# A change to a kernel

A Trainium2 kernel in raw Bass. Each change is traced through the code before it is run; then its result is given, and at the end why.

## The inputs

From the reference program:

~~~python
kernel_name = 'mk_xattn_ffn_d1_seqx_r4_a789c2'
~~~

The reference program's inputs, by name, type and shape:

~~~text
x: float32 [4, 512, 256]
ctx_1024: float32 [4, 512, 256]
L0_xattn_Wq: float32 [256, 256]
L0_xattn_bq: float32 [256]
L0_xattn_Wo: float32 [256, 256]
L0_xattn_bo: float32 [256]
L0_ffn_gate_w: float32 [8, 256]
L0_ffn_gate_b: float32 [8]
L0_ffn_w1: float32 [8, 256, 352]
L0_ffn_b1: float32 [8, 352]
L0_ffn_w3: float32 [8, 256, 352]
L0_ffn_b3: float32 [8, 352]
L0_ffn_w2: float32 [8, 352, 256]
L0_ffn_b2: float32 [8, 256]
L0_ffn_sw1: float32 [256, 352]
L0_ffn_sb1: float32 [352]
L0_ffn_sw3: float32 [256, 352]
L0_ffn_sb3: float32 [352]
L0_ffn_sw2: float32 [352, 256]
L0_ffn_sb2: float32 [256]
~~~

## The kernel

This version passes the check below. Parts that the changes do not touch are left out, as marked.

~~~python
from contextlib import ExitStack
import concourse.bass as bass
from concourse import mybir
ALU = mybir.AluOpType
ACT = mybir.ActivationFunctionType
AX_X = mybir.AxisListType.X
F32 = mybir.dt.float32
BF16 = mybir.dt.bfloat16
I32 = mybir.dt.int32
# ... lines 10 to 15 stand in the diff
    T = B * S
    NT = T // P
    TB = S // P
    DK = 16
    H = D // DK
    GH = 4
    NG = H // GH
    KC = D // P
    E, _, F = w1.shape
    FC = -(-F // P)
    FL = F - (FC - 1) * P
    MAX_BLOCKS = (T * TOP_K + E * (P - 1)) // P
    REG = T + P
    SPARE = E * REG
    SPARE_BLOCKS = MAX_BLOCKS - T * TOP_K // P
    assert S == 512 and D == 256 and H == 16 and FL % 32 == 0 and FL < P
    SCALE = float(DK) ** -0.5
    x_v = x.rearrange("b (j p) d -> b p j d", p=P)
    ctx_v = ctx_in.rearrange("b (j p) d -> b p j d", p=P)
    out_v = out.rearrange("b (j p) d -> (b j) p d", p=P)
    q_dram = nc.dram_tensor("q_parts", (B, 3 * NG, DK, GH * S), BF16).ap()
    k_dram = nc.dram_tensor("k_parts", (B, 3 * NG, DK, GH * S), BF16).ap()
    xs_dram = nc.dram_tensor("slot_rows", (SPARE + SPARE_BLOCKS * P, D), F32).ap()
    os_dram = nc.dram_tensor("block_results", (MAX_BLOCKS * P, D), F32).ap()
    with ExitStack() as stack:
        def sb(name, shape, dt=F32):
            return stack.enter_context(nc.sbuf_tensor(name, shape, dt))
        def sem(name):
            return stack.enter_context(nc.semaphore(name))
        xres = sb("xres", [P, NT, D])
        xn = sb("xn", [P, NT, D])
        wq_sb = sb("wq_sb", [P, KC, D])
        bq_sb = sb("bq_sb", [P, KC])
        bqs_sb = sb("bqs_sb", [P, KC])
# ... lines 50 to 62 stand in the diff
        rsum = sb("rsum", [P, S // 32])
        nmax = sb("nmax", [P, 2, GH * TB])
        mparts = sb("mparts", [P, 2, GH * TB], BF16)
        mT = sb("mT", [2 * GH * TB, P], BF16)
        sw13_sb = sb("sw13_sb", [P, KC, 2 * F])
        sw2_sb = sb("sw2_sb", [P, FC, D])
        sb13_sb = sb("sb13_sb", [P, FC, 2])
        gw_sb = sb("gw_sb", [P, KC, E])
        gb_sb = sb("gb_sb", [P, E])
        W13_N, W2_N, B13_N = E * KC * 2 * F, E * FC * D, E * 2 * F
        QK_N, V_N, PR_N, VG_N = NG * GH * S // 2, NT * D, 8 * S, 2 * TB * GH * 32
        arena = sb("arena", [P, max(W13_N + W2_N + B13_N, 2 * QK_N + V_N + PR_N + VG_N)])
# ... lines 75 to 80 stand in the diff
        o += PR_N
        v_grp = arena[:, o:o + VG_N].rearrange("p (r j h d) -> p r j h d", r=2, j=TB, h=GH)
        w13_sb = arena[:, 0:W13_N].rearrange("p (e k f) -> p e k f", e=E, k=KC)
        w2_sb = arena[:, W13_N:W13_N + W2_N].rearrange("p (e c d) -> p e c d", e=E, c=FC)
        b13_sb = arena[:, W13_N + W2_N:W13_N + W2_N + B13_N].rearrange("p (e f) -> p e f", e=E)
        PB = [("cst", 2 * TB * D), ("xT", KC * S), ("cT", KC * S), ("kf", KC * S), ("qf", KC * S),
              ("qparts", 3 * KC * S // 2), ("kparts", 3 * KC * S // 2)]
        FB = [("x2T", KC * T), ("sa", 2 * S), ("sz", 2 * S), ("shT", FC * S),
              ("xb", 2 * D), ("eo", 2 * D)]
        EB = [("xbT", 2 * D), ("ez", 2 * F), ("eh", 2 * F), ("ehT", 2 * FC * P)]
        assert sum(n for _, n in EB) <= KC * (T - S)
        work = sb("work", [P, max(sum(n for _, n in PB), sum(n for _, n in FB))])
        def carve(parts):
            at, got = 0, {}
            for name, n in parts:
                got[name] = work[:, at:at + n]
                at += n
            return got
        pb, fb, eb = carve(PB), carve(FB), carve(EB)
        cst = pb["cst"].rearrange("p (r j d) -> p r j d", r=2, j=TB)
        xT = pb["xT"].rearrange("p (k s) -> p k s", k=KC)
        cT = pb["cT"].rearrange("p (k s) -> p k s", k=KC)
        kf = pb["kf"].rearrange("p (k s) -> p k s", k=KC)
        qf = pb["qf"].rearrange("p (k s) -> p k s", k=KC)
        qparts = pb["qparts"].bitcast(BF16).rearrange("p (t k s) -> p t k s", t=3, k=KC)
        kparts = pb["kparts"].bitcast(BF16).rearrange("p (t k s) -> p t k s", t=3, k=KC)
# ... lines 107 to 153 left out
        ps = stack.enter_context(nc.psum_tensor("ps", [P, 8, 512], F32))
# ... lines 155 to 162 left out
        s_x = [sem(f"s_x{b}") for b in range(B)]
        s_c = [sem(f"s_c{r}") for r in range(2)]
        s_dve = sem("s_dve")
        s_act = sem("s_act")
        s_pool = sem("s_pool")
        s_ln = sem("s_ln")
        s_var = sem("s_var")
        s_y0 = sem("s_y0")
        s_xn = sem("s_xn")
        s_cTp = sem("s_cTp")
        s_xTp = sem("s_xTp")
        s_cT = sem("s_cT")
        s_xT = sem("s_xT")
        s_kp = sem("s_kp")
        s_qp = sem("s_qp")
        s_kf = sem("s_kf")
# ... lines 179 to 184 stand in the diff
        s_qd = sem("s_qd")
        s_st = [sem(f"s_st{g}") for g in range(NG)]
        s_mrow = [sem(f"s_mrow{g}") for g in range(NG)]
        s_ones = sem("s_ones")
        s_rp = sem("s_rp")
        s_rc = sem("s_rc")
        s_mp = sem("s_mp")
        s_mT = sem("s_mT")
        s_s2 = sem("s_s2")
        s_exp = sem("s_exp")
        s_pv = sem("s_pv")
        s_pvc = sem("s_pvc")
        s_vg = sem("s_vg")
        s_norm = sem("s_norm")
        s_gTp = sem("s_gTp")
        s_gT = sem("s_gT")
# ... lines 201 to 234 left out
        def loop(eng, lo, hi, body):
            with eng.Fori(lo, hi) as i:
                body(i)
# ... lines 238 to 241 left out
        SR = 7 * DK
# ... lines 243 to 257 left out
        def kinds(b, g):
            first, last = isinstance(b, int) and b == 0, isinstance(b, int) and b == B - 1
            return not first, not (last and g >= NG - 2), not (last and g == NG - 1)
        def batch_units(b):
            at, offs = 0, []
            for g in range(NG):
                offs.append(at)
                at += len(step_units(g, *kinds(b, g)))
            return offs, at
# ... lines 267 to 271 left out
        def _(sp):
# ... lines 273 to 275 left out
            def load(b, r, n):
                if n:
                    sp.wait_ge(s_cTp, 2 * (b - 1))
                sp.dma_start(cst[:, r, :, :], ctx_v[b]).then_inc(s_c[r], 16)
            sp.sem_inc(s_kd, 16)
# ... lines 281 to 283 left out
            for b in range(B):
                if b < 2:
                    load(b, b, 0)
                sp.dma_start(xres[:, TB * b:TB * b + TB, :], x_v[b]).then_inc(s_x[b], 16)
# ... lines 288 to 304 left out
            def parts_out(b, par, r):
                for ready, parts, dram, s in ((s_ks, kparts, k_dram, s_kd), (s_qs, qparts, q_dram, s_qd)):
# ... lines 307 to 309 left out
            def stacks(b, g):
                qd, kd = (dram[b].rearrange("(t g) d s -> g t d s", g=NG)[g] for dram in (q_dram, k_dram))
                for part in range(2):
                    rows = slice(3 * DK * part, 3 * DK * (part + 1))
                    sp.dma_start(q_st[rows, g, :, :].rearrange("p h s -> p (h s)"),
                                 qd[part:part + 1].to_broadcast([3, DK, GH * S])).then_inc(s_st[g], 16)
                    sp.dma_start(k_st[rows, g, :, :].rearrange("p h s -> p (h s)"), kd).then_inc(s_st[g], 16)
                rows = slice(6 * DK, 7 * DK)
                sp.dma_start(q_st[rows, g, :, :].rearrange("p h s -> p (h s)"), qd[2]).then_inc(s_st[g], 16)
                sp.dma_start(k_st[rows, g, :, :].rearrange("p h s -> p (h s)"), kd[0]).then_inc(s_st[g], 16)
            parts_out(0, 0, 0)
            load(2, 0, 1)
            sp.wait_ge(s_ones, 3)
            sp.wait_ge(s_kd, 32)
# ... lines 324 to 330 left out
            sp.wait_ge(s_kd, 16 * (B + 1))
# ... lines 332 to 338 left out
            def steps(b):
                _, _, _ = kinds(b, 0)
                last = isinstance(b, int) and b == B - 1
                for g in range(NG):
                    i = NG * b + g
                    if not (last and g == NG - 1):
                        mrow(b if g < NG - 1 else b + 1, (g + 1) % NG, i + 1)
                    if not last:
# ... lines 347 to 349 left out
            loop(sp, 1, B - 1, steps)
# ... lines 351 to 368 left out
            def rows_in(n, par, at):
                sp.wait_ge(s_xbp, n + 1)
                sp.dma_start(xb[:, par, :], xs_dram[bass.ds(at, P), :]).then_inc(s_xb[par], 16)
# ... lines 372 to 390 left out
            for j in range(NT):
                sp.wait_ge(s_fin, j + 1)
                sp.dma_start(out_v[j], xres[:, j, :]).then_inc(s_out, 16)
            sp.wait_ge(s_out, 16 * NT)
        @block.gpsimd
        def _(pool):
            chain = [0]
            def link(ins):
                chain[0] += 1
                ins.then_inc(s_pool, 1)
                pool.wait_ge(s_pool, chain[0])
# ... lines 402 to 404 left out
            link(pool.memset(ident[:, :], 0.0))
            link(pool.memset(ident_b[:, :], 0.0))
            link(pool.memset(tri[:, :], 1.0))
            for m in (ident, ident_b):
                pool.affine_select(out=m[:, :], in_=m[:, :], compare_op=ALU.not_equal, fill=1.0, base=0,
                                   pattern=[[-1, P]], channel_multiplier=1).then_inc(s_const, 1)
            pool.affine_select(out=tri[:, :], in_=tri[:, :], compare_op=ALU.is_gt, fill=0.0, base=0,
                               pattern=[[1, P]], channel_multiplier=-1).then_inc(s_const, 1)
            pool.memset(ones_b[:, :], 1.0).then_inc(s_const, 1)
            pool.iota(iota_e[:, :], [[1, E]], base=-E, channel_multiplier=0,
                      allow_small_or_imprecise_dtypes=True).then_inc(s_const, 1)
            pool.iota(iota_n[:, :], [[1, MAX_BLOCKS]], base=0, channel_multiplier=0,
                      allow_small_or_imprecise_dtypes=True).then_inc(s_const, 1)
            pool.iota(iota_c[:, :], [[P, NT]], base=0, channel_multiplier=0,
                      allow_small_or_imprecise_dtypes=True).then_inc(s_const, 1)
            pool.iota(iota_r[:, :], [[REG, E]], base=0, channel_multiplier=0,
                      allow_small_or_imprecise_dtypes=True).then_inc(s_const, 1)
            link(pool.memset(tB[:, :, :], 0.0))
# ... lines 423 to 438 stand in the diff
            def v_group(b, g):
                i = NG * b + g
                if i >= 2:
                    pool.wait_ge(s_pv, TB * (i - 1) + 2)
                pool.tensor_copy(v_grp[:, g % 2, :, :, 0:DK],
                                 v_all[:, TB * b:TB * b + TB, g, :, :].rearrange("p j d h -> p j h d")).then_inc(s_vg, 1)
            pool.wait_ge(s_v, 2 + 2 * B)
            for i in range(NG * B):
                v_group(i // NG, i % NG)
            for part, tiles in enumerate(((0, NT - TB), (NT - TB, NT))):
                pool.wait_ge(s_slots, part + 1)
                for j in range(*tiles):
                    for k in range(TOP_K):
                        pool.indirect_dma_start(
                            out=xs_dram, out_offset=bass.IndirectOffsetOnAxis(ap=slot[:, k, j:j + 1], axis=0),
                            in_=xn[:, j, :], in_offset=None).then_inc(s_scat, 16)
            pool.wait_ge(s_place, 1)
            pool.wait_ge(s_os[0], 16 * ((MAX_BLOCKS + 1) // 2) + 16)
            pool.wait_ge(s_os[1], 16 * (MAX_BLOCKS // 2) + 16)
            for j in range(NT):
                if j >= 4:
                    pool.wait_ge(s_fin, j - 3)
                for k in range(TOP_K):
                    pool.indirect_dma_start(
                        out=gath[:, j % 4, k, :], out_offset=None, in_=os_dram,
                        in_offset=bass.IndirectOffsetOnAxis(ap=place[:, k, j:j + 1], axis=0)).then_inc(s_g[j % 4], 16)
        @block.scalar
        def _(act):
            for s, n in ((s_cT, 2), (s_xT, 2), (s_kf, 2), (s_qf, 2), (s_exp, 2), (s_gT, 2),
                         (s_xbe, 1), (s_h, 2), (s_hT, 1)):
# ... lines 469 to 502 stand in the diff
                    for q in range(2):
                        act.wait_ge(s_s2, 2 * TB * i + 2 * t + q + 1)
                        r = 4 * (t % 2) + 2 * q
                        act.activation(probs[:, r:r + 2, :], ps[:, BS2 + 2 * q:BS2 + 2 * q + 2, :],
                                       ACT.Exp).then_inc(s_exp, 1)
            act.wait_ge(s_v, 2 + 2 * B)
            for i in range(NG):
                exps(i)
            def exps_and_guess(b):
# ... lines 512 to 518 stand in the diff
                    act.wait_ge(s_gTp, 2 * b + c + 1)
                    act.activation(x2T[:, b, c, :], ps[:, bank + c, :], ACT.Copy).then_inc(s_gT, 1)
            def exp_logits(part, lo, hi):
                act.wait_ge(s_lsh, part + 1)
                act.activation(lex[:, lo:hi, :], lsh[:, lo:hi, :], ACT.Exp).then_inc(s_lex, 1)
            def sh_first(b, c):
                rows = P if c < FC - 1 else FL
                act.wait_ge(s_up1, FC * b + c + 1)
                act.activation(sh_a[0:rows, c % 2, :], ps[0:rows, 2 * (c % 2), :], ACT.Identity,
                               bias=sb13_sb[0:rows, c, 0:1]).then_inc(s_a1, 1)
            def sh_silu(b, c):
                rows = P if c < FC - 1 else FL
                act.wait_ge(s_z1, FC * b + c + 1)
                if c == 0:
                    act.wait_ge(s_dn1, 4 * b + 4)
                act.activation(sh_hT[0:rows, c, :], sh_z[0:rows, c % 2, :], ACT.Silu).then_inc(s_h1, 1)
            def shared(b):
                sh_first(b, 0)
                sh_first(b, 1)
                sh_silu(b, 0)
                sh_first(b, 2)
                sh_silu(b, 1)
# ... lines 541 to 547 stand in the diff
            sh_first(0, 0)
            x2T_evac(B - 1, 4)
            sh_first(0, 1)
            sh_silu(0, 0)
            sh_first(0, 2)
            sh_silu(0, 1)
            sh_silu(0, 2)
            exp_logits(1, NT - TB, NT)
            for b in range(1, B - 1):
                shared(b)
            def x_evac(n, par):
                act.wait_ge(s_xbp, n + 3)
                act.wait_ge(s_up, n + 1)
                act.activation(xbT[:, par, :, :], ps[:, 0, 0:D].rearrange("p (k s) -> p k s", k=KC),
                               ACT.Copy).then_inc(s_xbe, 1)
            def h_make(n, par):
# ... lines 564 to 573 left out
            x_evac(1, 1)
            h_make(0, 0)
            def blocks(n, par, r):
                h_evac(n, par)
                x_evac(n + 2, par)
                h_make(n + 1, 1 - par)
            NP = (MAX_BLOCKS - 2) // 2 * 2
            pairs(act, NP, blocks)
            for n in range(NP, MAX_BLOCKS):
                h_evac(n, n % 2)
                if n + 2 < MAX_BLOCKS:
                    x_evac(n + 2, n % 2)
                if n + 1 < MAX_BLOCKS:
                    h_make(n + 1, 1 - n % 2)
            shared(B - 1)
        @block.vector
# ... lines 590 to 639 stand in the diff
                                    ps[:, 2 + half, :]).then_inc(s_v, 1)
                c0 = 3 * b
                dve.wait_ge(s_qf, 2 * b + 4)
                dve.wait_ge(s_qd, 16 * (b + 1))
# ... lines 644 to 649 stand in the diff
                dve.tensor_tensor(qparts[:, 2, :, :], qf[:, :, :], qparts[:, 1, :, :], ALU.subtract).then_inc(s_qs, 1)
            loop(dve, 0, B, project)
            at[0] += 3 * B
            STEP = GH * TB + 1 + 3
            A0 = at[0]
            def scores_tile(n, bank, u, par):
                dve.wait_ge(s_rp, n + 1)
                dve.tensor_reduce(nmax[:, par, u:u + 1], ps[:, BR + bank, :], AX_X, ALU.max, negate=True).then_inc(s_rc, 1)
            def max_parts(n, par, last_unit, c0):
                dve.wait_ge(s_rc, 3 + last_unit + 1)
                dve.wait_ge(s_rp, last_unit + 1)
                dve.tensor_copy(mparts[:, 0, :], nmax[:, par, :]).then_inc(s_dve, 1)
                dve.wait_ge(s_dve, c0 + 1)
                dve.tensor_tensor(mparts[:, 1, :], nmax[:, par, :], mparts[:, 0, :], ALU.subtract).then_inc(s_mp, 1)
            def max_rows(n, bank, after):
                dve.wait_ge(s_rp, n + 1)
# ... lines 666 to 671 left out
            def outputs_rsum(i, c0):
                dve.wait_ge(s_pvc, i + 2)
                dve.reciprocal(rsum[:, :], tA[:, :, DK]).then_inc(s_dve, 1)
            def outputs_scale(i, c0):
                dve.wait_ge(s_dve, c0 + 1)
                dve.tensor_tensor(tB[:, :, 0:DK], tA[:, :, 0:DK],
                                  rsum[:, :].rearrange("p (a b) -> p a b", b=1).to_broadcast([P, S // 32, DK]),
                                  ALU.mult).then_inc(s_dve, 1)
            def outputs_back(i, g, c0):
                dve.wait_ge(s_dve, c0 + 2)
                dve.transpose(aT[:, g, :], tB[:, :, :].rearrange("p a b -> p (a b)")).then_inc(s_norm, 1)
            def normalise(i, g, c0):
                outputs_copy(i)
                outputs_rsum(i, c0)
                outputs_scale(i, c0)
                outputs_back(i, g, c0)
            def x_one(n, bank, tile, k):
                dve.wait_ge(s_rp, n + 1)
                dve.tensor_tensor(xres[:, tile, :], ps[:, BR + bank, 0:D], xres[:, tile, :], ALU.add).then_inc(s_rc, 1)
# ... lines 691 to 703 left out
            def steps(b):
                offs, total = batch_units(b)
                rb = ring_base(b)
                for g in range(NG):
                    i = NG * b + g
                    with_wo, with_s1, with_m = kinds(b, g)
                    units = step_units(g, with_wo, with_s1, with_m)
                    c0 = A1 + 3 * i - 2 if with_m else A1 + 3 * i - 3
                    first_step = isinstance(i, int) and i == 0
                    if not first_step and not with_s1:
                        normalise(i - 1, (g - 1) % NG, c0)
                    for k, (kind, u) in enumerate(units):
                        n = rb + offs[g] + k
                        bank = bank_of(b, offs[g] + k)
                        if kind == "s1":
                            if u == 0:
                                dve.wait_ge(s_mp, i + 1)
# ... lines 721 to 727 stand in the diff
                            if u == 5 and not first_step:
                                outputs_rsum(i - 1, c0)
                            if u == 6 and not first_step:
                                outputs_scale(i - 1, c0)
                            if u == 7 and not first_step:
# ... lines 733 to 747 stand in the diff
                            dve.sem_inc(s_rc, 1)
# ... lines 749 to 756 stand in the diff
            steps(0)
            loop(dve, 1, B - 1, steps)
            steps(B - 1)
            normalise(NG * B - 1, NG - 1, A1 + 3 * (NG * B) - 4)
            for j in range(TB):
# ... lines 762 to 768 stand in the diff
                dve.tensor_copy(lg[:, TB * lo:TB * hi, :],
                                ps[:, bank, 0:TB * E * (hi - lo)].rearrange("p (j e) -> p j e", e=E)).then_inc(s_gl, 1)
            def sh_product(b, c):
                n = FC * b + c
                rows = P if c < FC - 1 else FL
                dve.wait_ge(s_a1, n + 1)
                if n >= 2:
                    dve.wait_ge(s_h1, n - 1)
                dve.scalar_tensor_tensor(sh_z[0:rows, c % 2, :], ps[0:rows, 2 * (c % 2) + 1, :],
                                         sb13_sb[0:rows, c, 1:2], sh_a[0:rows, c % 2, :],
                                         ALU.add, ALU.mult).then_inc(s_z1, 1)
            def sh_add(b, half):
                tile = TB * b + 2 * half
                dve.wait_ge(s_dn1, 4 * b + 2 * half + 6)
                dve.tensor_tensor(xres[:, tile:tile + 2, :],
                                  ps[:, 6 + half, :].rearrange("p (j d) -> p j d", j=2),
                                  xres[:, tile:tile + 2, :], ALU.add).then_inc(s_y1, 1)
            def link(ins):
                c[0] += 1
                ins.then_inc(s_dve, 1)
# ... lines 789 to 793 left out
            def choose(part, lo, hi):
                n, js = hi - lo, slice(lo, hi)
                link(dve.reduce_max(rt1[:, js], lg[:, js, :], axis=AX_X))
                dve.tensor_tensor(lsh[:, js, :], lg[:, js, :], over_e(rt1[:, js], n), ALU.subtract).then_inc(s_lsh, 1)
                dve.wait_ge(s_lex, part + 1)
                link(dve.reduce_sum(rt1[:, js], lex[:, js, :], axis=AX_X))
                link(dve.reciprocal(rt2[:, js], rt1[:, js]))
                link(dve.tensor_tensor(sco[:, js, :], lex[:, js, :], over_e(rt2[:, js], n), ALU.mult))
                link(dve.tensor_tensor(bia[:, js, :], sco[:, js, :], over_j(gb_sb[:, :], n), ALU.add))
                for k in range(TOP_K):
                    link(dve.reduce_max(rt1[:, js], bia[:, js, :], axis=AX_X))
                    link(dve.tensor_tensor(cand[:, js, :], bia[:, js, :], over_e(rt1[:, js], n), ALU.is_equal))
                    link(dve.tensor_tensor(cand[:, js, :], cand[:, js, :], over_j(iota_e[:, :], n), ALU.mult))
                    link(dve.tensor_reduce(rt2[:, js], cand[:, js, :], AX_X, ALU.min))
                    link(dve.tensor_tensor(oneh[:, k, js, :], over_j(iota_e[:, :], n), over_e(rt2[:, js], n), ALU.is_equal))
                    if k + 1 < TOP_K:
                        link(dve.scalar_tensor_tensor(bia[:, js, :], oneh[:, k, js, :], -3.0e38, bia[:, js, :],
                                                      ALU.mult, ALU.add))
                dve.tensor_tensor(selb[:, js, :], oneh[:, 0, js, :], oneh[:, 1, js, :], ALU.add).then_inc(s_sel, 1)
            def weights(lo, hi):
                js = slice(lo, hi)
                for k in range(TOP_K):
                    link(dve.tensor_tensor(cand[:, js, :], sco[:, js, :], oneh[:, k, js, :], ALU.mult))
                    link(dve.reduce_sum(rw[:, k, js], cand[:, js, :], axis=AX_X))
            def places():
                link(dve.scalar_tensor_tensor(shift[:, :], bend[:, 0:E], float(P), iota_r[:, :], ALU.mult, ALU.subtract))
                link(dve.tensor_tensor(cand[:, :, :], cnt[:, 0, :, :], cum[:, 0:NT, :], ALU.add))
                link(dve.tensor_tensor(cand[:, :, :], cand[:, :, :], over_j(shift[:, :], NT), ALU.add))
                for k in range(TOP_K):
                    link(dve.tensor_tensor(lsh[:, :, :], cand[:, :, :], oneh[:, k, :, :], ALU.mult))
                    link(dve.reduce_sum(slotf[:, k, :], lsh[:, :, :], axis=AX_X))
                dve.tensor_copy(place[:, :, :], slotf[:, :, :]).then_inc(s_place, 1)
            def take_counts(part, lo, hi):
                dve.wait_ge(s_cnt, part + 1)
                n = hi - lo
                dve.tensor_copy(cnt[:, :, lo:hi, :], ps[:, 7, 0:2 * n * E].rearrange(
                    "p (a j e) -> p a j e", a=2, j=n)).then_inc(s_cntc, 1)
                dve.wait_ge(s_cntc, part + 1)
            def slots(lo, hi):
                js = slice(lo, hi)
                for j in range(lo, hi):
                    link(dve.tensor_tensor(cum[:, j + 1, :], cnt[:, 1, j, :], cum[:, j, :], ALU.add))
                link(dve.tensor_tensor(cand[:, js, :], cnt[:, 0, js, :], cum[:, js, :], ALU.add))
                for k in range(TOP_K):
                    link(dve.tensor_tensor(lsh[:, js, :], cand[:, js, :], oneh[:, k, js, :], ALU.mult))
                    link(dve.reduce_sum(slotf[:, k, js], lsh[:, js, :], axis=AX_X))
                dve.tensor_copy(slot[:, :, js], slotf[:, :, js]).then_inc(s_slots, 1)
            def block_table():
                dve.tensor_copy(fill[:, :], cum[:, NT, :]).then_inc(s_fill, 1)
                link(dve.tensor_tensor(total[:, :], cum[:, NT, :], cum[:, 0, :], ALU.subtract))
# ... lines 844 to 847 left out
                link(dve.tensor_scalar(skip[:, :], nblk[:, :], -float(P), float(REG), ALU.mult, ALU.add))
                for e in range(E):
                    link(dve.tensor_tensor(bend[:, e + 1:e + 2], bend[:, e:e + 1], nblk[:, e:e + 1], ALU.add))
# ... lines 851 to 857 left out
                link(dve.tensor_tensor(cmpn[:, :, :], cmpn[:, :, :],
                                       skip[:, :].rearrange("p (a e) -> p a e", a=1).to_broadcast([P, MAX_BLOCKS, E]),
                                       ALU.mult))
                link(dve.reduce_sum(rowf[:, :], cmpn[:, :, :], axis=AX_X))
                link(dve.scalar_tensor_tensor(rowf[:, :], iota_n[:, :], float(P), rowf[:, :], ALU.mult, ALU.add))
# ... lines 863 to 900 left out
            def blocks(n, par):
# ... lines 902 to 905 left out
                dve.tensor_tensor(e_a[:, :], ps[:, 1 + 2 * par, 0:F], b13_sb[:, ex, 0:F], ALU.add).then_inc(s_dve, 1)
                dve.wait_ge(s_up, n + 3)
                dve.tensor_tensor(e_c[:, :], ps[:, 2 + 2 * par, 0:F], b13_sb[:, ex, F:2 * F], ALU.add).then_inc(s_upc, 1)
# ... lines 909 to 911 left out
                dve.tensor_tensor(e_z[:, par, :], e_a[:, :], e_c[:, :], ALU.mult).then_inc(s_z, 1)
# ... lines 913 to 927 left out
            def combine(j):
                dve.wait_ge(s_g[j % 4], 32 * (j // 4) + 32)
                dve.scalar_tensor_tensor(xres[:, j, :], gath[:, j % 4, 0, :], rw[:, 0, j:j + 1], xres[:, j, :],
                                         ALU.mult, ALU.add).then_inc(s_dve, 1)
                dve.wait_ge(s_dve, A4 + j + 1)
                dve.scalar_tensor_tensor(xres[:, j, :], gath[:, j % 4, 1, :], rw[:, 1, j:j + 1], xres[:, j, :],
                                         ALU.mult, ALU.add).then_inc(s_fin, 1)
            between = {0: [lambda: sh_product(B - 1, 0)], 1: [lambda: sh_product(B - 1, 1)],
                       2: [lambda: sh_product(B - 1, 2)], 6: [lambda: sh_add(B - 1, 0), lambda: sh_add(B - 1, 1)]}
            for j in range(NT):
                if j == NT - TB:
                    dve.wait_ge(s_y1, 1 + 2 * B)
                for step in between.get(j, []):
                    step()
                combine(j)
        @block.tensor
        def _(pe):
            for s, n in ((s_kp, 2), (s_qp, 2), (s_vp, 2), (s_pv, 2), (s_dn1, 4), (s_xbp, 2),
                         (s_up, 2), (s_hp, 2), (s_o, 2)):
                pe.sem_inc(s, n)
# ... lines 948 to 965 stand in the diff
                    for k in range(KC):
                        ins = pe.matmul(ps[:, 6 + c, :], wq_sb[:, k, P * c:P * c + P], cT[:, k, :],
                                        start=(k == 0), stop=(k == KC - 1))
                    ins.then_inc(s_kp, 1)
                pe.wait_ge(s_xT, 2 * b + 4)
                pe.wait_ge(s_qf, 2 * b + 2)
                for c in range(KC):
                    for k in range(KC):
                        ins = pe.matmul(ps[:, 4 + c, :], wq_sb[:, k, P * c:P * c + P], xT[:, k, :],
                                        start=(k == 0), stop=(k == KC - 1))
                    ins.then_inc(s_qp, 1)
                pe.wait_ge(s_kf, 2 * b + 4)
                for j in range(TB):
                    for c in range(KC):
                        ins = pe.transpose(ps[:, 2 + j // 2, D * (j % 2) + P * c:D * (j % 2) + P * c + P],
                                           kf[:, c, P * j:P * j + P], ident[:, :])
                    if j % 2:
                        ins.then_inc(s_vp, 1)
            def xn_tile(b, j, c):
                return xn[:, TB * b + j, P * c:P * c + P]
            for b in range(B):
                project(b, b % 2, b // 2)
            pe.wait_ge(s_v, 2 + 2 * B)
            pe.wait_ge(s_qf, 2 + 2 * B)
            pe.wait_ge(s_ones, 3)
            def scores_for_max(n, bank, slot_, u):
                j, c = u // TB, u % TB
                pe.wait_ge(s_rc, n + 1)
                pe.matmul(ps[:, BR + bank, :], q_st[0:SR, slot_, j, P * c:P * c + P], k_st[0:SR, slot_, j, :],
# ... lines 995 to 1000 left out
            def out_projection(n, bank, j):
                pe.wait_ge(s_rc, n + 1)
                for g in range(NG):
                    ins = pe.matmul(ps[:, BR + bank, 0:D], aT[:, g, P * j:P * j + P], wo_sb[:, g, :],
                                    start=(g == 0), stop=(g == NG - 1))
                ins.then_inc(s_rp, 1)
            def weighted_sum(i, g, t):
# ... lines 1008 to 1011 left out
                for j in range(GH):
                    ins = pe.matmul(ps[32 * j:32 * j + 32, BPV, :], v_grp[:, g % 2, t, j, :],
                                    probs[:, 4 * (t % 2) + j, :], start=(t == 0), stop=(t == TB - 1))
                ins.then_inc(s_pv, 1)
# ... lines 1016 to 1022 left out
            def steps(b):
                offs, total = batch_units(b)
                rb = ring_base(b)
                for g in range(NG):
# ... lines 1027 to 1033 left out
                    for t in range(TB):
                        for q in range(2):
                            pe.wait_ge(s_exp, 2 * TB * i + 2 * t + q + 1)
                            for j in (2 * q, 2 * q + 1):
                                ins = pe.matmul(ps[:, BS2 + j, :], k_st[0:SR + 2, g, j, P * t:P * t + P],
                                                q_st[0:SR + 2, g, j, :], start=True, stop=True)
                            ins.then_inc(s_s2, 1)
# ... lines 1041 to 1058 left out
            loop(pe, 1, B - 1, steps)
# ... lines 1060 to 1063 left out
            def router_transpose(b, bank):
                pe.wait_ge(s_xn, B + b + 1)
                pe.wait_ge(s_gT, 2 * b + 2)
                for c in range(KC):
                    for j in range(TB):
                        ins = pe.transpose(ps[:, bank + c, P * j:P * j + P], xn_tile(b, j, c), ident[:, :])
                    ins.then_inc(s_gTp, 1)
            def router_product(b, bank):
                pe.wait_ge(s_gT, 2 * b + 4)
                for j in range(TB):
                    at = E * (TB * b + j if b < B - 1 else j)
                    for k in range(KC):
                        ins = pe.matmul(ps[:, bank, at:at + E], x2T[:, b, k, P * j:P * j + P], gw_sb[:, k, :],
                                        start=(k == 0), stop=(k == KC - 1))
                ins.then_inc(s_gp, 1)
            def counts(part, lo, hi):
                pe.wait_ge(s_sel, part + 1)
                pe.wait_ge(s_y1, 2 * part + 1)
                sel = selb[:, lo:hi, :].rearrange("p j e -> p (j e)")
                n = (hi - lo) * E
                pe.matmul(ps[:, 7, 0:n], tri[:, :], sel, start=True, stop=True)
                pe.matmul(ps[:, 7, n:2 * n], ones_b[:, :], sel, start=True, stop=True).then_inc(s_cnt, 1)
            def sh_up(b, c):
# ... lines 1087 to 1090 left out
                for half in range(2):
                    for k in range(KC):
                        ins = pe.matmul(ps[0:rows, 2 * (c % 2) + half, :],
                                        sw13_sb[:, k, F * half + P * c:F * half + P * c + rows],
                                        x2T[:, b, k, :], start=(k == 0), stop=(k == KC - 1))
                ins.then_inc(s_up1, 1)
            def sh_down(b):
                pe.wait_ge(s_h1, FC * b + FC)
                pe.wait_ge(s_y1, 2 * b + 1)
                for j in range(TB):
                    for c in range(FC):
                        rows = P if c < FC - 1 else FL + 1
                        ins = pe.matmul(ps[:, 6 + j // 2, D * (j % 2):D * (j % 2) + D], sh_hT[0:rows, c, P * j:P * j + P],
                                        sw2_sb[0:rows, c, :], start=(c == 0), stop=(c == FC - 1))
                    ins.then_inc(s_dn1, 1)
# ... lines 1106 to 1139 left out
            def x_transpose(n, par, r):
                pe.wait_ge(s_xb[par], 16 * r + 16)
                pe.wait_ge(s_xbe, n + 1)
                for k in range(KC):
                    ins = pe.transpose(ps[:, 0, P * k:P * k + P], xb[:, par, P * k:P * k + P], ident[:, :])
                ins.then_inc(s_xbp, 1)
            def up(n, par, half, ex):
# ... lines 1147 to 1149 left out
                for k in range(KC):
                    ins = pe.matmul(ps[:, 1 + 2 * par + half, 0:F], xbT[:, par, k, :],
                                    w13_sb[:, ex, k, F * half:F * half + F], start=(k == 0), stop=(k == KC - 1))
                ins.then_inc((s_upa, s_up)[half], 1)
            def h_transpose(n, par):
                pe.wait_ge(s_h, n + 3)
                pe.wait_ge(s_hT, n + 1)
                for c in range(FC):
                    rows = P if c < FC - 1 else FL
                    ins = pe.transpose(ps[0:rows, 5, P * c:P * c + P], e_h[:, par, P * c:P * c + rows], ident[:, :])
                ins.then_inc(s_hp, 1)
            def down(n, par, ex):
                pe.wait_ge(s_hT, n + 2)
                pe.wait_ge(s_oe, n + 1)
                for c in range(FC):
                    rows = P if c < FC - 1 else FL + 1
                    ins = pe.matmul(ps[:, 6 + par, 0:D], e_hT[0:rows, par, c, :], w2_sb[0:rows, ex, c, :],
                                    start=(c == 0), stop=(c == FC - 1))
                ins.then_inc(s_o, 1)
# ... lines 1169 to 1217 left out
~~~

## The check

Each version is built for the chip and then run in the instruction-level simulator with its race detector on. The run must end, and the outputs must be finite and agree with the reference within bounds. A version can fail by a data race, a semaphore race, a deadlock, NaN or inf, wrong values, a read of memory that it has not written, or a refusal by the build. The simulator fills memory that was never written with NaN and refuses most reads of bytes that still belong to an earlier tile.

## Change 1, to the kernel above

~~~diff
--- before.py
+++ after.py
@@ -10,6 +10,7 @@
 P = 128
 EPS = 1e-5
 TOP_K = 2
+BF16_PAIR_OF_ONES = (1.0 + 127 / 2 ** 14)
 def xattn_moe_kernel(nc, x, ctx_in, wq, bq, wo, bo, gate_wt, gate_b, w1, b1, w3, b3, w2, b2,
                      sw1, sb1, sw3, sb3, sw2, sb2, out):
     B, S, D = x.shape
@@ -50,13 +51,13 @@
         wo_sb = sb("wo_sb", [P, NG, D])
         ident = sb("ident", [P, P])
         ident_b = sb("ident_b", [P, P], BF16)
-        stats = sb("stats", [P, TB, 6])
-        mv = sb("mv", [P, TB, 2])
-        var = sb("var", [P, TB])
-        lnv = sb("lnv", [P, TB])
-        y0 = sb("y0", [P, TB])
-        newt = sb("newt", [P, TB])
-        rstd = sb("rstd", [P, TB])
+        stats = sb("stats", [P, NT, 6])
+        mv = sb("mv", [P, NT, 2])
+        var = sb("var", [P, NT])
+        lnv = sb("lnv", [P, NT])
+        y0 = sb("y0", [P, NT])
+        newt = sb("newt", [P, NT])
+        rstd = sb("rstd", [P, NT])
         aT = sb("aT", [P, NG, S])
         tA = sb("tA", [P, S // 32, 32])
         tB = sb("tB", [P, S // 32, 32])
@@ -75,6 +76,7 @@
         q_st = arena[:, 0:QK_N].bitcast(BF16).rearrange("p (g h s) -> p g h s", g=NG, h=GH)
         k_st = arena[:, QK_N:2 * QK_N].bitcast(BF16).rearrange("p (g h s) -> p g h s", g=NG, h=GH)
         o = 2 * QK_N
+        k_ones = arena[96:128, QK_N:2 * QK_N]
         v_all = arena[:, o:o + V_N].rearrange("p (j g d h) -> p j g d h", j=NT, g=NG, h=GH)
         o += V_N
         probs = arena[:, o:o + PR_N].rearrange("p (r s) -> p r s", r=8)
@@ -179,6 +181,8 @@
         s_qf = sem("s_qf")
         s_vp = sem("s_vp")
         s_v = sem("s_v")
+        s_kc = sem("s_kc")
+        s_kr = sem("s_kr")
         s_ks = sem("s_ks")
         s_qs = sem("s_qs")
         s_kd = sem("s_kd")
@@ -423,16 +427,10 @@
             pool.memset(tB[:, :, DK:DK + 1], 1.0).then_inc(s_const, 1)
             pool.sem_inc(s_ks, 1)
             def split(b):
-                pool.wait_ge(s_kf, 2 * b + 4)
-                pool.wait_ge(s_kd, 16 * (b + 1))
-                pool.wait_ge(s_pool, 4 + 3 * b)
-                pool.tensor_copy(kparts[:, 0, :, :], kf[:, :, :]).then_inc(s_pool, 1)
-                pool.wait_ge(s_pool, 5 + 3 * b)
+                pool.wait_ge(s_kc, 2 * b + 1)
                 pool.wait_ge(s_vp, 2 * b + 4)
-                pool.tensor_tensor(kf[:, :, :], kf[:, :, :], kparts[:, 0, :, :], ALU.subtract).then_inc(s_pool, 1)
-                pool.wait_ge(s_pool, 6 + 3 * b)
-                pool.tensor_copy(kparts[:, 1, :, :], kf[:, :, :]).then_inc(s_pool, 1)
-                pool.wait_ge(s_pool, 7 + 3 * b)
+                pool.tensor_tensor(kf[:, :, :], kf[:, :, :], kparts[:, 0, :, :], ALU.subtract).then_inc(s_kr, 1)
+                pool.wait_ge(s_kc, 2 * b + 2)
                 pool.tensor_tensor(kparts[:, 2, :, :], kf[:, :, :], kparts[:, 1, :, :], ALU.subtract).then_inc(s_ks, 1)
             for b in range(B):
                 split(b)
@@ -469,34 +467,46 @@
                 act.sem_inc(s, n)
             act.wait_ge(s_bq, 16)
             act.activation(bqs_sb[:, :], bq_sb[:, :], ACT.Copy, scale=SCALE).then_inc(s_act, 1)
-            def rstd_guess(n):
+            def rstd_guess(n, lo=0, hi=TB):
                 act.wait_ge(s_var, n + 1)
-                act.activation(lnv[:, :], var[:, :], ACT.Ln).then_inc(s_act, 1)
+                act.activation(lnv[:, lo:hi], var[:, lo:hi], ACT.Ln).then_inc(s_act, 1)
                 act.wait_ge(s_act, n + 2)
-                act.activation(y0[:, :], lnv[:, :], ACT.Exp, scale=-0.5).then_inc(s_y0, 1)
-            for n in range(B):
-                rstd_guess(n)
-            def evac(b):
+                act.activation(y0[:, lo:hi], lnv[:, lo:hi], ACT.Exp, scale=-0.5).then_inc(s_y0, 1)
+            def ctx_evac(b):
                 act.wait_ge(s_kp, 2 * b + 2)
                 for c in range(KC):
                     act.wait_ge(s_cTp, 2 * b + c + 1)
                     act.activation(cT[:, c, :], ps[:, 2 + c, :], ACT.Copy).then_inc(s_cT, 1)
+            def tokens_evac(b):
                 act.wait_ge(s_qp, 2 * b + 2)
                 for c in range(KC):
                     act.wait_ge(s_xTp, 2 * b + c + 1)
                     act.activation(xT[:, c, :], ps[:, c, :], ACT.Copy).then_inc(s_xT, 1)
+            def k_evac(b):
                 act.wait_ge(s_vp, 2 * b + 2)
                 act.wait_ge(s_ks, b + 1)
                 for c in range(KC):
                     act.wait_ge(s_kp, 2 * b + c + 3)
                     act.activation(kf[:, c, :], ps[:, 6 + c, :], ACT.Identity, bias=bq_sb[:, c:c + 1]).then_inc(s_kf, 1)
+            def q_evac(b):
                 act.wait_ge(s_qs, b + 1)
                 for c in range(KC):
                     act.wait_ge(s_qp, 2 * b + c + 3)
                     act.activation(qf[:, c, :], ps[:, 4 + c, :], ACT.Identity, bias=bqs_sb[:, c:c + 1],
                                    scale=SCALE).then_inc(s_qf, 1)
+            def evac(b):
+                tokens_evac(b)
+                ctx_evac(b)
+                k_evac(b)
+                q_evac(b)
             act.wait_ge(s_act, 1)
-            loop(act, 0, B, evac)
+            rstd_guess(0)
+            ctx_evac(0)
+            rstd_guess(1, TB, NT)
+            tokens_evac(0)
+            k_evac(0)
+            q_evac(0)
+            loop(act, 1, B, evac)
             def exps(i):
                 for t in range(TB):
                     act.wait_ge(s_pv, TB * i + t + 1)
@@ -512,7 +522,7 @@
                 for g in range(NG):
                     exps(NG * b + g)
                     if g == 1:
-                        rstd_guess(B - 1 + b)
+                        rstd_guess(1 + b)
             loop(act, 1, B, exps_and_guess)
             def x2T_evac(b, bank):
                 for c in range(KC):
@@ -541,7 +551,7 @@
                 sh_silu(b, 2)
             x2T_evac(0, 3)
             x2T_evac(1, 3)
-            rstd_guess(2 * B - 1)
+            rstd_guess(1 + B)
             for b in range(2, B - 1):
                 x2T_evac(b, 3)
             exp_logits(0, 0, NT - TB)
@@ -590,50 +600,57 @@
         def _(dve):
             for s, n in ((s_v, 2), (s_qs, 1), (s_rc, 3), (s_pvc, 1), (s_y1, 1), (s_upc, 2), (s_oe, 2)):
                 dve.sem_inc(s, n)
-            dve.memset(k_st[96:128, :, :, :], 1.0).then_inc(s_ones, 1)
+            N_LN = 2 * TB + 4
+            LN_X1 = 2 * NT + 8
+            def norm_stats(at, tile, n=TB):
+                for j in range(n):
+                    dve.bn_stats(stats[:, at + j, :], xres[:, tile + j, :]).then_inc(s_ln, 1)
+            def norm_means(at=0, n=TB):
+                for j in range(at, at + n):
+                    dve.bn_aggr(mv[:, j, :], stats[:, j, :]).then_inc(s_ln, 1)
+            def norm_var(done, at=0, n=TB):
+                dve.wait_ge(s_ln, done)
+                dve.tensor_scalar_add(var[:, at:at + n], mv[:, at:at + n, 1], EPS).then_inc(s_var, 1)
+            def norm_rstd(done, guess, at=0, n=TB):
+                js = slice(at, at + n)
+                dve.wait_ge(s_y0, guess + 1)
+                dve.wait_ge(s_var, guess + 1)
+                dve.tensor_tensor(newt[:, js], y0[:, js], y0[:, js], ALU.mult).then_inc(s_ln, 1)
+                dve.wait_ge(s_ln, done + 1)
+                dve.tensor_tensor(newt[:, js], newt[:, js], var[:, js], ALU.mult).then_inc(s_ln, 1)
+                dve.wait_ge(s_ln, done + 2)
+                dve.tensor_scalar(newt[:, js], newt[:, js], -0.5, 1.5, ALU.mult, ALU.add).then_inc(s_ln, 1)
+                dve.wait_ge(s_ln, done + 3)
+                dve.tensor_tensor(rstd[:, js], newt[:, js], y0[:, js], ALU.mult).then_inc(s_ln, 1)
+            def norm_apply(done, at, tile):
+                dve.wait_ge(s_ln, done)
+                for j in range(TB):
+                    ins = dve.tensor_scalar(xn[:, tile + j, :], xres[:, tile + j, :], mv[:, at + j, 0:1],
+                                            rstd[:, at + j:at + j + 1], ALU.subtract, ALU.mult)
+                ins.then_inc(s_xn, 1)
+            dve.wait_ge(s_x[0], 16)
+            norm_stats(0, 0)
+            dve.wait_ge(s_ln, TB)
+            norm_means()
+            norm_var(2 * TB)
+            for b in range(1, B):
+                dve.wait_ge(s_x[b], 16)
+                norm_stats(TB * b, TB * b)
+            norm_rstd(NT + TB, 0)
+            norm_apply(NT + TB + 4, 0, 0)
+            norm_means(TB, NT - TB)
+            norm_var(2 * NT + 4, TB, NT - TB)
+            dve.memset(k_ones, BF16_PAIR_OF_ONES).then_inc(s_ones, 1)
             for r in range(2):
                 dve.memset(v_grp[:, r, :, :, DK:32], 1.0).then_inc(s_ones, 1)
-            N_LN = 2 * TB + 4
-            def norm_stats(n, b):
-                for j in range(TB):
-                    dve.bn_stats(stats[:, j, :], xres[:, TB * b + j, :]).then_inc(s_ln, 1)
-            def norm_means(n):
-                for j in range(TB):
-                    dve.bn_aggr(mv[:, j, :], stats[:, j, :]).then_inc(s_ln, 1)
-            def norm_var(n):
-                dve.wait_ge(s_ln, N_LN * n + 2 * TB)
-                dve.tensor_scalar_add(var[:, :], mv[:, :, 1], EPS).then_inc(s_var, 1)
-            def norm_rstd(n):
-                c0 = N_LN * n + 2 * TB
-                dve.wait_ge(s_y0, n + 1)
-                dve.wait_ge(s_var, n + 1)
-                dve.tensor_tensor(newt[:, :], y0[:, :], y0[:, :], ALU.mult).then_inc(s_ln, 1)
-                dve.wait_ge(s_ln, c0 + 1)
-                dve.tensor_tensor(newt[:, :], newt[:, :], var[:, :], ALU.mult).then_inc(s_ln, 1)
-                dve.wait_ge(s_ln, c0 + 2)
-                dve.tensor_scalar(newt[:, :], newt[:, :], -0.5, 1.5, ALU.mult, ALU.add).then_inc(s_ln, 1)
-                dve.wait_ge(s_ln, c0 + 3)
-                dve.tensor_tensor(rstd[:, :], newt[:, :], y0[:, :], ALU.mult).then_inc(s_ln, 1)
-            def norm_apply(n, b):
-                dve.wait_ge(s_ln, N_LN * (n + 1))
-                for j in range(TB):
-                    ins = dve.tensor_scalar(xn[:, TB * b + j, :], xres[:, TB * b + j, :], mv[:, j, 0:1],
-                                            rstd[:, j:j + 1], ALU.subtract, ALU.mult)
-                ins.then_inc(s_xn, 1)
-            def layer_norm(n, b):
-                norm_stats(n, b)
-                dve.wait_ge(s_ln, N_LN * n + TB)
-                norm_means(n)
-                norm_var(n)
-                norm_rstd(n)
-                norm_apply(n, b)
-            for b in range(B):
-                dve.wait_ge(s_x[b], 16)
-                if b:
-                    dve.wait_ge(s_xn, b)
-                layer_norm(b, b)
+            norm_rstd(2 * NT + 4, 1, TB, NT - TB)
+            for b in range(1, B):
+                norm_apply(LN_X1, TB * b, TB * b)
             at = [0]
             def project(b):
+                dve.wait_ge(s_kf, 2 * b + 4)
+                dve.wait_ge(s_kd, 16 * (b + 1))
+                dve.tensor_copy(kparts[:, 0, :, :], kf[:, :, :]).then_inc(s_kc, 1)
                 for half in range(2):
                     dve.wait_ge(s_vp, 2 * b + half + 3)
                     dve.tensor_copy(v_all[:, bass.ds(TB * b + 2 * half, 2), :, :, :].rearrange("p j g d h -> p (j g d h)"),
@@ -644,6 +661,8 @@
                 dve.tensor_copy(qparts[:, 0, :, :], qf[:, :, :]).then_inc(s_dve, 1)
                 dve.wait_ge(s_dve, c0 + 1)
                 dve.tensor_tensor(qf[:, :, :], qf[:, :, :], qparts[:, 0, :, :], ALU.subtract).then_inc(s_dve, 1)
+                dve.wait_ge(s_kr, b + 1)
+                dve.tensor_copy(kparts[:, 1, :, :], kf[:, :, :]).then_inc(s_kc, 1)
                 dve.wait_ge(s_dve, c0 + 2)
                 dve.tensor_copy(qparts[:, 1, :, :], qf[:, :, :]).then_inc(s_dve, 1)
                 dve.wait_ge(s_dve, c0 + 3)
@@ -721,7 +740,7 @@
                                 if g == 1 and with_wo:
                                     dve.wait_ge(s_rc, rb + offs[1] + 3)
                             if g == 1 and with_wo and u == 10:
-                                dve.wait_ge(s_ln, N_LN * (B - 1 + b) + TB)
+                                dve.wait_ge(s_ln, LN_X1 + N_LN * (b - 1) + TB)
                             scores_tile(n, bank, u, g % 2)
                             if u == 4 and not first_step:
                                 outputs_copy(i - 1)
@@ -733,15 +752,15 @@
                                 outputs_back(i - 1, (g - 1) % NG, c0)
                             if g == 1 and with_wo:
                                 if u == 0:
-                                    norm_stats(B - 1 + b, b - 1)
+                                    norm_stats(0, TB * (b - 1))
                                 if u == 10:
-                                    norm_means(B - 1 + b)
+                                    norm_means()
                                 if u == 11:
-                                    norm_var(B - 1 + b)
+                                    norm_var(LN_X1 + N_LN * (b - 1) + 2 * TB)
                             if g == 2 and u == 8 and with_wo:
-                                norm_rstd(B - 1 + b)
+                                norm_rstd(LN_X1 + N_LN * (b - 1) + 2 * TB, 1 + b)
                             if g == 2 and u == 9 and with_wo:
-                                norm_apply(B - 1 + b, b - 1)
+                                norm_apply(LN_X1 + N_LN * b, 0, TB * (b - 1))
                         elif kind == "m":
                             max_rows(n, bank, lambda: dve.wait_ge(s_mrow[g], 32 * (b + 1)))
                             dve.wait_ge(s_mT, i + 2)
@@ -749,8 +768,8 @@
                         else:
                             x_one(n, bank, TB * (b - 1) + u, k)
                     if g == 2 and with_wo and not with_s1:
-                        norm_rstd(B - 1 + b)
-                        norm_apply(B - 1 + b, b - 1)
+                        norm_rstd(LN_X1 + N_LN * (b - 1) + 2 * TB, 1 + b)
+                        norm_apply(LN_X1 + N_LN * b, 0, TB * (b - 1))
                     if with_s1:
                         s1_last = max(k for k, (kind, u) in enumerate(units) if kind == "s1")
                         max_parts(i + 2, g % 2, rb + offs[g] + s1_last, c0 + 2)
@@ -762,7 +781,13 @@
                 x_one(RING_END + j, (bank_of(1, 0) + (RING_END - ring_base(1)) + j) % 3, TB * (B - 1) + j, j)
             A2 = A1 + 3 * NG * B - 4 + 2
             dve.wait_ge(s_rc, 3 + RING_END + TB)
-            layer_norm(2 * B - 1, B - 1)
+            last = LN_X1 + N_LN * (B - 1)
+            norm_stats(0, NT - TB)
+            dve.wait_ge(s_ln, last + TB)
+            norm_means()
+            norm_var(last + 2 * TB)
+            norm_rstd(last + 2 * TB, 1 + B)
+            norm_apply(last + N_LN, 0, NT - TB)
             c = [A2]
             def logits(lo, hi, bank):
                 dve.wait_ge(s_gp, hi)
@@ -948,18 +973,26 @@
             pe.wait_ge(s_const, 12)
             pe.wait_ge(s_wq, 16)
             def project(b, par, r):
-                pe.wait_ge(s_c[par], 16 * r + 16)
-                pe.wait_ge(s_v, 2 * b + 2)
-                for c in range(KC):
-                    for j in range(TB):
-                        ins = pe.transpose(ps[:, 2 + c, P * j:P * j + P], cst[:, par, j, P * c:P * c + P], ident[:, :])
-                    ins.then_inc(s_cTp, 1)
-                pe.wait_ge(s_xn, b + 1)
-                pe.wait_ge(s_xT, 2 * b + 2)
-                for c in range(KC):
-                    for j in range(TB):
-                        ins = pe.transpose(ps[:, c, P * j:P * j + P], xn_tile(b, j, c), ident[:, :])
-                    ins.then_inc(s_xTp, 1)
+                def ctx_transpose():
+                    pe.wait_ge(s_c[par], 16 * r + 16)
+                    pe.wait_ge(s_v, 2 * b + 2)
+                    for c in range(KC):
+                        for j in range(TB):
+                            ins = pe.transpose(ps[:, 2 + c, P * j:P * j + P], cst[:, par, j, P * c:P * c + P], ident[:, :])
+                        ins.then_inc(s_cTp, 1)
+                def tokens_transpose():
+                    pe.wait_ge(s_xn, b + 1)
+                    pe.wait_ge(s_xT, 2 * b + 2)
+                    for c in range(KC):
+                        for j in range(TB):
+                            ins = pe.transpose(ps[:, c, P * j:P * j + P], xn_tile(b, j, c), ident[:, :])
+                        ins.then_inc(s_xTp, 1)
+                if b == 0:
+                    ctx_transpose()
+                    tokens_transpose()
+                else:
+                    tokens_transpose()
+                    ctx_transpose()
                 pe.wait_ge(s_cT, 2 * b + 4)
                 pe.wait_ge(s_kf, 2 * b + 2)
                 for c in range(KC):
~~~

### Trace

1. Hunks in order.
 - A new constant, `BF16_PAIR_OF_ONES`.
 - `stats, mv, var, lnv, y0, newt, rstd` grow from TB to NT columns.
 - `k_ones`, an fp32 view of arena rows 96:128, columns QK_N:2*QK_N.
 - New semaphores `s_kc` and `s_kr`.
 - Pool `split` loses two copies and their `s_pool` counts.
 - Scalar: `rstd_guess` takes slices, `evac` is split and reordered, and the loop starts at 1.
 - Vector: the ones memset goes through `k_ones`, the layer norms are batched, and two k copies move into `project`.
 - `s_ln` targets are rebuilt in the steps and the tail.
 - TensorE: for b >= 1, tokens are transposed before ctx.

2. Growth: 6+2+5 = 13 floats for each added column, so 52*(NT-TB) bytes per partition. That is small, and no total can be formed from the printed lines.

3. `s_ln` by hand. The first stats give TB and the first means 2*TB, matching `norm_var(2 * TB)`. Stats of the other batches add NT-TB, giving NT+TB, the `done` of `norm_rstd(NT + TB, 0)`. Its four steps give NT+TB+4, matching `norm_apply(NT + TB + 4, 0, 0)`. The means add NT-TB, giving 2*NT+4, and four more give 2*NT+8 = `LN_X1`. Every later norm adds TB+TB+4 = `N_LN`. At b=1 the base is LN_X1, at b=B-1 it is LN_X1+N_LN*(B-2), and the tail uses LN_X1+N_LN*(B-1). Counts agree.

4. Guess numbers. Scalar runs n = 0, then 1, then 1+b for b = 1..B-1 (2..B), then 1+B. Vector asks for guesses 0, 1, 1+b, 1+B. `s_act` stands at 1 after `bqs_sb`, and each Ln adds one, so `s_act >= n + 2` holds exactly after Ln n. Slices agree too: guess 1 writes `y0[:, TB:NT]`, and `norm_rstd(..., 1, TB, NT - TB)` reads it. Later guesses use 0:TB, as do `norm_means()` and `norm_var`. Are the other batches' stats complete when `norm_means(TB, NT - TB)` reads them? Yes, since `norm_apply` has just waited for NT+TB+4, which includes them.

5. Could the start deadlock? Scalar does guess 0, `ctx_evac(0)`, then guess 1, which needs `s_var` 2. Vector raises that after `norm_apply` of batch 0, which needs only guess 0 and the x loads. TensorE at b=0 does ctx first, waiting on `s_c[0]`, and then tokens at `s_xn` 1. `ctx_evac(0)` needs `s_kp` 2, preset. No cycle. For b=1 TensorE does tokens, needing `s_xn` 2 and `s_xT` 4, while Scalar's `evac(1)` starts with `tokens_evac`, needing `s_qp` 4, already met by `q_evac(0)`. The orders match. The x loads stand in lines partly left out (288 to 304).

6. The k split. Vector copies part 0 after `s_kf` 2b+4 and `s_kd` 16(b+1), raising `s_kc` to 2b+1. Pool subtracts after that and after `s_vp` 2b+4, which covers TensorE's reads of `kf`, and raises `s_kr` to b+1. Vector waits `s_kr, b + 1`, copies part 1 and raises `s_kc` to 2b+2. Pool makes part 2 and raises `s_ks`. At b=0 these are 1, 1, 2; at b=B-1 they are 2B-1, B, 2B. The next `kf` write waits `s_ks, b + 1`, after both readers of the old data. Overwriting parts 1 and 2 follows the `s_kd` wait through `s_kc`. Does Vector wait on Pool while Pool waits on Vector? Pool's subtract needs only part 0 and TensorE's `s_vp`; Vector's v copies come before the `s_kr` wait, so nothing cycles.

7. `s_pool` users: the four printed `link` calls remain, and the chain is counted in Python. No printed wait beyond those names it, so removing three increments per batch strands nothing printed.

8. The ones memset. Old: `dve.memset(k_st[96:128, :, :, :], 1.0)`, each bf16 element 1.0, i.e. 0x3F80. New: `dve.memset(k_ones, BF16_PAIR_OF_ONES)` on fp32 words. The range is right: QK_N:2*QK_N is `k_st`'s range, each word holding two bf16 elements, and rows 96:128 match. Is the word right? A pair of ones is 0x3F803F80. Its low mantissa is 0x3F80 = 16256 = 127*2^7, over 2^23, which is 127/2^16. The code has `127 / 2 ** 14`: mantissa 127*2^9 = 65024 = 0xFE00, so the word is 0x3F80FE00. The high half is 1.0. The low half, 0xFE00, has sign 1, exponent 252 and mantissa 0, which is -2^125, about -4.25e37.

9. Are those bytes overwritten before use? `stacks` writes `k_st` rows 0:96 in two parts of 48 and then `slice(6 * DK, 7 * DK)`, rows 96:112. Rows 112:128 keep the memset. The first score product uses `0:SR` with SR = 7*16 = 112, so it never sees them. The second uses `k_st[0:SR + 2, g, j, P * t:P * t + P]` against `q_st[0:SR + 2, ...]`, so rows 112 and 113 enter. These multiply the two parts of the negated row maximum (`mparts` hi and lo; the move in `mrow` is left out).

10. Consequence. For odd keys the term is 1*(-m), as intended. For even keys it is (-2^125)*(-m) = +4.25e37*m. The maximum over 512 keys is positive for ordinary rows, so the score is near 1e37 or overflows. `act.activation(probs..., ACT.Exp)` then gives +inf; the Trainium skill's ScalarE page gives +inf as exp's result for +inf, and an argument near 1e37 is far past fp32's exp range. In `weighted_sum`, inf times `v_grp` of mixed signs sums to NaN, and the ones column sums to inf, whose reciprocal 0 times inf is NaN too. `xres` and the output follow.

11. Weighing: the ordering changes in steps 3 to 7 close on printed lines. The wrong power in the constant reaches every second key of every head on every schedule, with no earlier fault found. Inf should appear in `probs` in the first attention step, then NaN. The forecast is a failure by NaN or inf.

Verdict before the run: it produces NaN or inf (chance of passing: 2 in 100).

### Result

The version produced NaN or inf.

~~~text
NonfiniteError: dt.float32@ps_set+1536:[[4096, 128], [1, 1024]]_acted has 65536 nonfinite elements, 50%
~~~

## Trying a fix

Trace step 8 found it, steps 9 and 10 its path. In `ps_set+1536`, 1536 is three banks of 512; `[1, 1024]` matches the two banks of the probs Exp. The 65536 nonfinite elements, 50%, fit the even keys' partitions. `BF16_PAIR_OF_ONES` must supply 0x3F803F80.

~~~diff
--- before.py
+++ after.py
@@ -11,5 +11,5 @@
 EPS = 1e-5
 TOP_K = 2
-BF16_PAIR_OF_ONES = (1.0 + 127 / 2 ** 14)
+BF16_PAIR_OF_ONES = (1.0 + 127 / 2 ** 16)
 def xattn_moe_kernel(nc, x, ctx_in, wq, bq, wo, bo, gate_wt, gate_b, w1, b1, w3, b3, w2, b2,
                      sw1, sb1, sw3, sb3, sw2, sb2, out):
~~~

With 127 / 2 ** 16 the fp32 fraction is 127 * 2 ** 7 = 0x3F80, represented exactly, so both halves of every word in `k_ones` are bf16 1.0. No count, address or space total changes. The remaining risk is a race in the reordered layer norms or the k split that the early stop hid; steps 3, 4 and 6 found their counts sound, so a pass is likely. Chance of passing: 92 in 100.

The patched version passed the check.

The pass confirms the constant and, in the simulator, the reordered norms and the k split running with it; no hunk was tested alone, and the patched version was not run on a chip. The patch cures the fault, adds no wait and gives up nothing of the change. Another place to mend would be the memset, back on `k_st[96:128, :, :, :]` with 1.0, which would give up the fp32 words.

## Why change 1 failed

The deciding rule is the bf16 bit layout, from the code's `bitcast(BF16)`: an fp32 word stored there is read as two elements, and both halves have to be right. Before the change, the memset wrote 1.0 through the bf16 view, so no word had to be composed. A chip would be harmed too: the same bytes enter its matmul and put the even keys' scores off by about 4.25e37 times the row maximum (not run).

The trace in hindsight. The forecast was right, and step 8 decided it by writing out the word 0x3F80FE00; step 9 showed that rows 112 and 113 survive to the product. Recounted and holding: 127*2^9 = 65024, 0xFE00 as -2^125, 7*16 = 112, `LN_X1` = 2*NT+8, and 52 bytes per added column.

Steps 9 and 10 rested on left-out lines for the negated maximum in the `q_st` rows, and step 10 on a guess that the maximum is positive; the 50% count fits both. Step 5 misplaced the x loads in lines 288 to 304: the printed line just before those, `sp.dma_start(xres[:, TB * b:TB * b + TB, :], x_v[b])`, issues them. The NaN that step 10 carries on to `xres` was not seen: the run stopped at the Exp. The patched version's pass agrees with the closures in steps 3 to 7 in the simulator.

To carry over. When elements of a narrow dtype are written as words of a wider one, write out the word's bits and decode every element in it, then find which of them survive later writes and are read.
